# A change to a kernel

A Trainium2 kernel in raw Bass for eight cores. Each change is traced through the code before it is run; then its result is given, and at the end why.

## The inputs

From the reference program:

~~~python
kernel_name = 'mk_adj_resnorm_d4_adj_r2_98d504'
~~~

The reference program's inputs, by name, type and shape, before any split over the cores:

~~~text
x: float32 [2048, 512]
adj: float32 [2048, 2048]
L1_gnn_rel_pair_index: int32 [10000, 2]
L1_gnn_Wq: float32 [512, 512]
L1_gnn_bq: float32 [512]
L1_gnn_Wk: float32 [512, 512]
L1_gnn_bk: float32 [512]
L2_gnn_adj_scaling_factor: float32 []
L2_gnn_weight: float32 [512, 512]
L2_gnn_wgt_alpha: float32 []
L2_gnn_act_alpha: float32 []
L2_gnn_act_alpha2: float32 []
L3_gnn_W_q: float32 [512, 512]
L3_gnn_b_q: float32 [512]
L3_gnn_W_k: float32 [512, 512]
L3_gnn_b_k: float32 [512]
L3_gnn_W_v: float32 [512, 512]
L3_gnn_b_v: float32 [512]
~~~

## The kernel

This version passes the check below. Parts that the changes do not touch are left out, as marked.

~~~python
from contextlib import ExitStack
import numpy as np
import concourse.bass as bass
import concourse.mybir as mybir
FP32 = mybir.dt.float32
FP16 = mybir.dt.float16
INT32 = mybir.dt.int32
ALU = mybir.AluOpType
ACT = mybir.ActivationFunctionType
AX = mybir.AxisListType
CORES = 8
P = 128
N = 2048
D = 512
T = N // P
OWN = T // CORES
K4 = D // P
HALF = N // 2
HT = HALF // P
# ... lines 20 to 30 left out
MAGIC = 12582912.0
ACT_STEPS = 15.0
# ... lines 33 to 49 left out
CHECKS_SECOND = [(n,) for n in range(4, 14)] + [(14, 15)]
WEIGHTS_AT = (12, 12, 14, 14)
WEIGHT_PARTS = ((0, 0), (0, 1), (1, 0), (1, 1))
VERDICT_AT = 4
CHOICE_AT = 11
Q_AT = 2
T_AT = 3
SCORES_AT = (5, 6)
def ds(i, n):
    return bass.ds(i, n)
def wait_apart(eng, semaphore, n, waited):
    eng.wait_ge(semaphore, n)
    eng.sem_inc(waited, 1)
def convolve(pe, mem, m, b, tiles):
    for k in tiles:
        for h in range(2):
            w = mem.big[:, ds(m, 1), (h * T + k) * P:(h * T + k + 1) * P].rearrange("p a b -> p (a b)")
            last = pe.matmul(mem.psum[:, b, :], w, mem.sup[:, k, :], start=(k == 0 and h == 0),
                             stop=(k == T - 1 and h == 1), skip_group_check=True)
    return last
def load_weights(eng, mem, a):
    for v, n in zip(mem.raw, ("W_q", "W_k", "W_vT")):
        eng.dma_start(v, a[n].rearrange("(k p) d -> p k d", p=P)).then_inc(mem.sem("weights_in"), 16)
def weights_high(act, mem, loaded):
    act.wait_ge(mem.sem("weights_in"), loaded)
    for v, pair in zip(mem.raw, mem.weight_pairs):
        act.activation(pair[:, 0], v, ACT.Copy, scale=S64).then_inc(mem.sem("weights_high"), 1)
def weights_low(dve, mem, pairs_before):
    for i, (v, pair) in enumerate(zip(mem.raw, mem.weight_pairs)):
        dve.wait_ge(mem.sem("weights_high"), pairs_before + i + 1)
        high, low = (pair[:, h].rearrange("p a b -> p (a b)") for h in range(2))
        dve.scalar_tensor_tensor(low, v.rearrange("p a b -> p (a b)"), S64, high, ALU.mult, ALU.subtract)\
            .then_inc(mem.sem("weights_low"), 1)
class Memory:
    def __init__(self, nc, ctx):
        self.nc, self.ctx, self.sems = nc, ctx, {}
        self.big = ctx.enter_context(nc.sbuf_tensor("big", [P, T, 4096], FP16))
        self.arena = ctx.enter_context(nc.sbuf_tensor("arena", [P, ARENA // 4], FP32))
        self.psum = ctx.enter_context(nc.psum_tensor("psum", [P, 8, 512], FP32))
# ... lines 89 to 95 stand in the diff
        self.at = 0
        self.minus_half = self.col()
        self.f_out = self.col()
        self.relation_cols = self.col(13)
        self.at_first = self.at
    def sem(self, name):
        if name not in self.sems:
            self.sems[name] = self.nc.alloc_semaphore(name=name)
        return self.sems[name]
    def clear_sems(self):
        self.nc.clear_and_free_semaphores(list(self.sems.values()))
        self.nc.all_engine_barrier()
# ... lines 108 to 114 stand in the diff
        assert at % 4 == 0 and at + size <= ARENA, (at, size)
        v = self.arena[:, at // 4:(at + size) // 4]
        if dt != FP32:
            v = v.bitcast(dt)
        if len(dims) > 1:
            n = "abcd"[:len(dims)]
            v = v.rearrange(f"p ({' '.join(n)}) -> p {' '.join(n)}", **dict(zip(n, dims)))
        return v
    def bank16(self, b, n=8):
        nb = n // 8
        return self.psum[:, b:b + nb, :].rearrange("p a b -> p (a b)").bitcast(FP16)\
            .rearrange("p (a b) -> p a b", a=n)
def structured(nc, mem, a, x2_dram, rows_dram, out, flag, out_stored, CT, CHUNKS):
    mem.at = mem.at_first
    SLOTS_CHOSEN = (CT - OWN) * P
    OTHERS = T - OWN
    CHUNK = CT * P // CHUNKS
    CJ = CHUNK // P
    scores_at = SCORES_AT[:CHUNKS - 1]
    psum, ident, carve, col = mem.psum, mem.ident, mem.carve, mem.col
    def S(name):
        return mem.sem(f"slots{CT}_{name}")
    flat = mem.big[:].rearrange("p a b -> p (a b)")
    B = flat[:, 0:T * N].rearrange("p (k n) -> p k n", n=N)
    pair_a = flat[:, T * N:T * N + 2 * T * D].rearrange("p (k h d) -> p k h d", h=2, d=D)
    pair_b = flat[:, T * N + 2 * T * D:T * N + 4 * T * D].rearrange("p (k h d) -> p k h d", h=2, d=D)
    v1, v2, v3 = pair_a, pair_b, pair_a
    unread = [pair_b[:, 4 * b:4 * b + 4].rearrange("p k h d -> p (k h d)").bitcast(FP32) for b in range(2)]
    part_sum = [pair_b[:, 8 + n].rearrange("p h d -> p (h d)").bitcast(FP32) for n in range(len(FILLERS))]
    fillers = {job[0][0]: (n, job[-1][2]) for n, job in enumerate(FILLERS)}
    qT = [pair_a[:, T - 2 + b, 0, :].rearrange("p (k c) -> p k c", c=P) for b in range(2)]
    x = carve(0, [T, D], FP32)
    x3 = carve(0, [T, 2, D], FP16)
    stage = [carve(32768 + 8192 * s, [N], FP32) for s in range(SLOTS)]
    wraw = pair_b[:, T - K4:T].rearrange("p k h d -> p (k h d)").bitcast(FP32).rearrange("p (k d) -> p k d", d=D)
    hbuf = [carve(57344 + 2048 * b, [D], FP32) for b in range(2)]
    qbuf, sbuf = carve(61440, [D], FP32), carve(63488, [D], FP32)
    r_row = carve(65536, [N], FP32)
    wq8 = carve(73728, [K4, D], FP16)
    ident_f, r_turned = carve(73728, [P], FP32), carve(74240, [P], FP32)[0:T, :]
    q16 = [carve(77824 + 1024 * b, [D], FP16) for b in range(2)]
# ... lines 156 to 161 left out
    far, place, fits = (carve(69792 + 64 * i, [OTHERS], FP32) for i in range(3))
    d_left, node_ids = carve(69984, [T], FP32), carve(70048, [T], FP32).bitcast(INT32)
    ones = carve(72704, [P], FP16)
    node_of = carve(72960, [CT - OWN], FP32).bitcast(INT32)
    d_sel, d_turned = carve(73056, [CT], FP32), carve(73120, [P], FP32)[0:CT, :]
    d_row = carve(CT * D * 4, [CT * P], FP32)
    gathered = carve((T - K4) * D * 4, [N], FP32)
    wq, wk = carve(32768, [2, K4, D], FP16), carve(40960, [2, K4, D], FP16)
    raw3 = carve(49152, [K4, D], FP32)
    q_pair, t_pair = carve(49152, [2, K4, OWN * P], FP16), carve(53248, [2, K4, OWN * P], FP16)
    rows = [carve(57344 + 4 * CT * P * i, [CT * P], FP32) for i in range(OWN)]
    h3buf = [carve(74752 + 2048 * b, [D], FP32) for b in range(2)]
    smask = [carve(at, [CHUNK], FP16) for at in (78848, 70656, 71680)]
    after = pair_b.rearrange("p k h d -> p (k h d)")
    xT = after[:, 0:2 * K4 * CT * P].rearrange("p (c n) -> p c n", n=CT * P)
    free = 2 * K4 * CT * P
    bT = [after[:, free + N * b:free + N * (b + 1)].rearrange("p (k c) -> p k c", c=P) for b in range(2)]
    b_slots = [after[:, free + 2 * N:free + 3 * N], carve(66560, [N], FP16)]
    free += 3 * N
    tmp = [after[:, free + 2 * OWN * P * b:free + 2 * OWN * P * (b + 1)].bitcast(FP32) for b in range(2)]
    def late(at, dims, dt):
        size = int(np.prod(dims)) * (1 if dt == FP16 else 2)
        assert at // 2 + size <= T * N
        v = flat[:, at // 2:at // 2 + size]
        v = v.bitcast(FP32) if dt == FP32 else v
        n = "abc"[:len(dims)]
        return v.rearrange(f"p ({' '.join(n)}) -> p {' '.join(n)}", **dict(zip(n, dims))) if len(dims) > 1 else v
    p_pair = [late(4 * CT * P * i, [2, CT * P], FP16) for i in range(OWN)]
    pT = [late(4 * CT * P * (OWN + i), [2, CT, P], FP16) for i in range(OWN)]
    wv_raw, wv = late(18432, [K4, D], FP32), late(26624, [2, K4, D], FP16)
    bv_raw, bv = late(34816, [D], FP32)[0:1, :], late(49152, [2, D], FP16)[0:1]
    att = [late(36864 + 2048 * i, [D], FP32) for i in range(OWN)]
    att_pair = [late(40960 + 2048 * i, [2, D], FP16) for i in range(OWN)]
    attT = [late(45056 + 2048 * i, [2 * K4, P], FP16) for i in range(OWN)]
    a_diag, r, d64, y_scale, e, dz = (col(T) for _ in range(6))
    row_sum, count, beta, miss, f_col = (col(T) for _ in range(5))
    alpha, newton, asym, lone = e, f_col, dz, a_diag
    deg = col()
# ... lines 200 to 205 stand in the diff
    b_q, b_k, b_k_pair = (row_sum[:, 0:K4], row_sum[:, K4:2 * K4],
                          row_sum[:, 2 * K4:3 * K4].bitcast(FP16).rearrange("p (h k) -> p h k", h=2))
    f_sel, fits_all = r[:, 0:CT], e[:, 0:1]
    ci, tops = y_scale[:, 0:2], e[:, 1:1 + CHUNKS * OWN]
    top_early, bias_early, bias_last, top = (dz[:, OWN * i:OWN * (i + 1)] for i in range(4))
    below, weight = dz[:, 4 * OWN:6 * OWN], dz[:, 6 * OWN:8 * OWN]
    totals = beta[:, 0:CHUNKS * OWN]
    total, part_total, inv, early_scale, last_scale = (a_diag[:, OWN * i:OWN * (i + 1)] for i in range(5))
    good_rows, top_good = wstats[:, T + 1:T + 2], wstats[:, T + 2:T + 4]
    def landed(n):
        return 16 * sum(2 if i < T else 1 for i in range(n % SLOTS, n + 1, SLOTS))
    CHECK = T
    LOADS = CHECK + 2 * T
    def turned_slot(i):
        return stage[(CHECK + 2 * i) % SLOTS][:, i * P:N]
    def plain_slot(i):
        return stage[(CHECK + 2 * i + 1) % SLOTS][:, i * P:N]
    def slot_free(n):
        if n < T:
            return [("row_sum", n + 1), ("B_made", n + 1)]
        i, plain = divmod(n - CHECK, 2)
        return [("miss" if plain else "asym", i + 1)]
    SECOND, THIRD = HT, HT + T
    FIRST_BANKS = (0, 1, 2, 4, 5, 6, 7, 0)
    def bank(s):
        if s < 0:
            return RESIDENT
        if s < SECOND:
            return FIRST_BANKS[s]
        return s % 3 if s < THIRD else (s - THIRD) % 2
    def bank_free(s):
        if s >= THIRD:
            m = s - THIRD
            return ("h_made", T - 1 + m) if m < 2 else ("h3_made", m - 1)
        if s < 0:
            return "part_sum", len(FILLERS)
        if s < SECOND + 3:
            users = [b for b in range(HT)] + [bank(n) for n in range(SECOND)]
# ... lines 244 to 250 left out
    EARLY = OWN * (CHUNKS - 1)
# ... lines 252 to 256 left out
    with nc.Block() as block:
# ... lines 258 to 306 left out
        @block.gpsimd
        def _(pool):
            jump_ahead(pool)
            step = [0]
            def chained(ins):
                step[0] += 1
                ins.then_inc(S("pool_chain"), 1)
                pool.wait_ge(S("pool_chain"), step[0])
            pool.memset(mem.minus_half, -0.5).then_inc(S("setup"), 1)
            pool.memset(ident[:], 0.0).then_inc(S("setup"), 1)
            pool.memset(mem.mean_matrix[:], 1.0 / P).then_inc(S("setup"), 1)
            pool.wait_ge(S("setup"), 3)
            pool.affine_select(out=ident[:], in_=ident[:], compare_op=ALU.not_equal, fill=1.0, base=0,
                               pattern=[[-1, P]], channel_multiplier=1).then_inc(S("setup"), 1)
            pool.wait_ge(S("diag_in"), 16)
            chained(pool.tensor_scalar(a_diag, a_diag, 1e-12, None, ALU.max))
            chained(pool.tensor_tensor(r, a_diag, mem.minus_half.to_broadcast([P, T]), ALU.pow))
            chained(pool.tensor_tensor(newton, r, r, ALU.mult))
            chained(pool.tensor_tensor(newton, newton, a_diag, ALU.mult))
            chained(pool.tensor_scalar(newton, newton, -0.5, 1.5, ALU.mult, ALU.add))
            pool.tensor_tensor(r, r, newton, ALU.mult).then_inc(S("r_made"), 1)
            pool.wait_ge(S("r_made"), 1)
            chained(pool.tensor_tensor(d64, a_diag, r, ALU.mult))
            chained(pool.tensor_scalar(y_scale, d64, 1.0 / S64, None, ALU.mult))
            pool.tensor_scalar(d64, d64, S64, None, ALU.mult).then_inc(S("d_made"), 1)
            pool.wait_ge(S("d_made"), 1)
            for k in range(T):
                c = slice(k, k + 1)
                pool.wait_ge(S("row_sum"), k + 1)
                chained(pool.tensor_scalar(deg, row_sum[:, c], 1.0, None, ALU.add))
                chained(pool.tensor_tensor(e[:, c], deg, mem.minus_half, ALU.pow))
                pool.tensor_tensor(dz[:, c], e[:, c], d64[:, c], ALU.mult).then_inc(S("dz"), 1)
                pool.wait_ge(S("dz"), k + 1)
            chained(pool.tensor_tensor(beta, e, r, ALU.mult))
            chained(pool.tensor_tensor(alpha, a_diag, e, ALU.mult))
            chained(pool.tensor_tensor(lone, row_sum, a_diag, ALU.subtract))
            pool.tensor_scalar(beta, beta, S64, None, ALU.mult).then_inc(S("u_scales"), 1)
            pool.wait_ge(S("w_var"), 1)
            pool.tensor_tensor(wtmp[2], wvar, mem.minus_half, ALU.pow).then_inc(S("w_rstd"), 1)
# ... lines 346 to 353 stand in the diff
                        .then_inc(S("choice_setup"), 1)
                    pool.memset(ones, 1.0).then_inc(S("choice_setup"), 1)
                    pool.iota(node_ids, pattern=[[P, T]], base=0, channel_multiplier=1).then_inc(S("choice_setup"), 1)
                    pool.memset(lower, 1.0).then_inc(S("choice_setup"), 1)
                    pool.wait_ge(S("choice_setup"), 4)
                    pool.affine_select(out=lower, in_=lower, compare_op=ALU.is_gt, fill=0.0, base=0,
                                       pattern=[[1, P]], channel_multiplier=-1).then_inc(S("choice_setup"), 1)
            def gather(t):
                if t >= CT:
                    return
                if t > OWN:
                    pool.wait_ge(S("b_slots"), t - OWN)
                pool.indirect_dma_start(gathered, None, a["adjT"],
                                        bass.IndirectOffsetOnAxis(ap=node_of[:, t - OWN:t - OWN + 1], axis=0))\
                    .then_inc(S("gathered"), 16)
            def x2_again(t):
                if t >= CT:
                    return
                pool.indirect_dma_start(x[:, t, :], None, x2_dram,
                                        bass.IndirectOffsetOnAxis(ap=node_of[:, t - OWN:t - OWN + 1], axis=0))\
                    .then_inc(S(f"x2_in{t}"), 16)
            pool.wait_ge(S("node_of"), 1)
            pool.wait_ge(S("h_made"), T)
            gather(OWN)
            gather(OWN + 1)
            for b in range(2):
                pool.wait_ge(S(f"x2_stored{b}"), 16 * (T // 2))
            x2_again(OWN)
            for m in range(CT + OWN):
                pool.wait_ge(S("aggr"), T + m + 1)
                chained(pool.tensor_scalar(ve, mv[:, 1:2], EPS if m < CT else S64 * S64 * EPS, None, ALU.add))
                pool.tensor_tensor(g, ve, mem.minus_half, ALU.pow).then_inc(S("rstd"), 1)
                pool.wait_ge(S("rstd"), T + m + 1)
                gather(m + OWN + 2)
                x2_again(m + OWN + 1)
        @block.scalar
        def _(act):
            jump_ahead(act)
            def summed(k):
# ... lines 393 to 395 left out
                act.activation(unread[k % 2], stage[k % SLOTS], ACT.Copy, accum_out=row_sum[:, k:k + 1])\
                    .then_inc(S("row_sum"), 1)
            def v1_high(k):
                act.wait_ge(S("dz"), k + 1)
                act.activation(v1[:, k, 0, :], x[:, k, :], ACT.Copy, scale=dz[:, k:k + 1]).then_inc(S("v1_high"), 1)
            def v2_high(i):
                act.wait_ge(S("w_made"), i + 1)
                if i == T - K4:
                    act.wait_ge(S("wq8"), 1)
                act.activation(v2[:, i, 0, :], hbuf[i % 2], ACT.Copy, scale=alpha[:, i:i + 1])\
                    .then_inc(S("v2_high"), 1)
            def squared(i):
                part = plain_slot(i)
                act.wait_ge(S("rho"), i + 1)
                act.activation(part, part, ACT.Square, bias=mem.minus_half).then_inc(S("squared"), 1)
                act.wait_ge(S("squared"), i + 1)
                act.activation(part, part, ACT.Square, bias=minus_quarter, accum_out=miss[:, i:i + 1])\
                    .then_inc(S("miss"), 1)
            act.wait_ge(S("setup"), 4)
            act.activation(quarter, mem.minus_half, ACT.Square).then_inc(S("quarter"), 1)
            act.wait_ge(S("quarter"), 1)
            act.activation(minus_quarter, quarter, ACT.Copy, scale=-1.0).then_inc(S("quarter"), 1)
            for k in range(T):
                summed(k)
                v1_high(k)
            act.wait_ge(S("quarter"), 2)
            for i in range(T):
                v2_high(i)
                if i - 1 in CHECKS_FIRST:
                    squared(CHECKS_FIRST[i - 1])
            def qT_out(m):
                act.wait_ge(S("qT_psum"), m + 1)
                if m >= 2:
                    act.wait_ge(S("sup_psum"), m - 1)
                act.activation(qT[m % 2], mem.bank16(4 + m % 2)[:, 0:K4, :], ACT.Copy).then_inc(S("qT_made"), 1)
            def support(m):
                act.wait_ge(S("sup_psum"), m + 1)
                if m >= 1:
                    act.wait_ge(S("v3_low"), m)
                act.activation(sbuf, psum[:, 6 + m % 2, :], ACT.Relu, scale=c_sup).then_inc(S("s_a"), 1)
            def v3_high(m):
                act.wait_ge(S("s_c"), m + 1)
                act.activation(v3[:, m, 0, :], sbuf, ACT.Copy, scale=d64[:, m:m + 1]).then_inc(S("v3_high"), 1)
            def weight_high(n, half):
# ... lines 440 to 452 stand in the diff
                if m >= 2:
                    support(m - 2)
                if 0 < m <= len(CHECKS_SECOND):
                    for n in CHECKS_SECOND[m - 1]:
                        squared(n)
                if m >= 2:
                    v3_high(m - 2)
                for part, at in zip(WEIGHT_PARTS, WEIGHTS_AT):
                    if m == at:
# ... lines 462 to 467 stand in the diff
            support(T - 1)
            v3_high(T - 1)
            def turned(t, n):
                if t >= CT:
                    return
                number = (t - OWN) * ROUNDS + n
                act.wait_ge(S("bT_psum"), number + 1)
                if n == 0 and t >= OWN + 2:
                    act.wait_ge(S("p3_done"), t - 1)
                    act.wait_ge(S("rows_made"), OWN * (t - 1))
                part = slice(T // ROUNDS * n, T // ROUNDS * (n + 1))
                act.activation(bT[t % 2][:, part, :], mem.bank16(6 + n), ACT.Copy).then_inc(S("b_turned"), 1)
            def x3_high(m):
                act.wait_ge(S("x3_made"), m + 1)
                act.activation(x3[:, m, 0, :], h3buf[m % 2], ACT.Copy).then_inc(S("x3_high"), 1)
            def xT_out(m):
                act.wait_ge(S("xT_psum"), m + 1)
                act.activation(xT[:, :, m * P:(m + 1) * P], mem.bank16(3), ACT.Copy).then_inc(S("xT_made"), 1)
            def high_of(pair, made, high, n):
                act.wait_ge(S(made), n + 1)
                act.activation(pair[:, 0, n, :], tmp[n % 2], ACT.Copy).then_inc(S(high), 1)
            for n in range(ROUNDS):
                turned(OWN, n)
            def numerators(n):
                i, c = UNITS[n]
                part = rows[i][:, c * CHUNK:(c + 1) * CHUNK]
                act.wait_ge(S("bias"), i + 1 if n < EARLY else OWN + i + 1)
                bias = (bias_early if n < EARLY else bias_last)[:, i:i + 1]
                act.activation(part, part, ACT.Exp, bias=bias, scale=1.0 / ZS,
                               accum_out=totals[:, CHUNKS * i + c:CHUNKS * i + c + 1]).then_inc(S("exp"), 1)
                act.wait_ge(S("exp"), n + 1)
                act.activation(p_pair[i][:, 0, c * CHUNK:(c + 1) * CHUNK], part, ACT.Copy).then_inc(S("p_high"), 1)
            x3_high(0)
            for m in range(OWN, CT):
                if m > OWN:
                    x3_high(m - 1)
                if m == Q_AT + 1:
                    for n in range(K4):
# ... lines 506 to 520 left out
                if m == CT - 1:
                    act.wait_ge(S("wv_in"), 16)
                    act.activation(wv[:, 0], wv_raw, ACT.Copy, scale=S64).then_inc(S("wv_high"), 1)
                    act.wait_ge(S("bv_in"), 16)
                    act.activation(bv[:, 0, :], bv_raw, ACT.Copy, scale=S64).then_inc(S("bv_high"), 1)
# ... lines 526 to 530 left out
            act.activation(weight, below, ACT.Exp, scale=1.0 / ZS).then_inc(S("weight"), 1)
            def attended_early(i):
                act.wait_ge(S("pv_early"), i + 1)
                act.wait_ge(S("scales"), 1)
                act.activation(att[i], psum[:, 6 + i, :], ACT.Copy, scale=early_scale[:, i:i + 1])\
                    .then_inc(S("att_early"), 1)
            def att_high(i):
                act.wait_ge(S("att"), i + 1)
                act.activation(att_pair[i][:, 0, :], att[i], ACT.Copy).then_inc(S("att_high"), 1)
            def attT_out(i, h):
                n = 2 * i + h
                act.wait_ge(S("attT_psum"), n + 1)
                act.activation(attT[i][:, K4 * h:K4 * (h + 1), :], mem.bank16(attT_bank[n])[:, 0:K4, :], ACT.Copy)\
# ... lines 544 to 551 left out
        def _(dve):
            jump_ahead(dve)
            step = [0]
            def chained(ins):
                step[0] += 1
                ins.then_inc(S("dve_chain"), 1)
                dve.wait_ge(S("dve_chain"), step[0])
# ... lines 559 to 571 left out
            def first_out(i):
                w = hbuf[i % 2]
# ... lines 574 to 584 left out
            def v2_low(i):
                dve.wait_ge(S("v2_high"), i + 1)
                dve.scalar_tensor_tensor(v2[:, i, 1, :], hbuf[i % 2], alpha[:, i:i + 1], v2[:, i, 0, :],
# ... lines 588 to 602 left out
            def weight_steps():
# ... lines 604 to 611 left out
                dve.tensor_scalar(wq8, wraw, MAGIC, MAGIC, ALU.add, ALU.subtract).then_inc(S("wq8"), 1)
            def constants():
                dve.wait_ge(S("scalars_in"), 16)
                chained(dve.reciprocal(r_act, act_alpha))
                chained(dve.tensor_scalar(r_steps, r_act, ACT_STEPS, None, ALU.mult))
                chained(dve.reciprocal(wtmp[1], act_alpha2))
                chained(dve.tensor_scalar(wtmp[0], act_alpha, 1.0 / ACT_STEPS, 1.0 / WGT_STEPS, ALU.mult, ALU.mult))
# ... lines 619 to 623 left out
                chained(dve.tensor_scalar(mem.f_out, wtmp[2], 1.0 / (ACT_STEPS * S64 * S64), None, ALU.mult))
# ... lines 625 to 638 left out
            dve.wait_ge(S("setup"), 4)
            dve.tensor_copy(ident_f, ident[:]).then_inc(S("ident_f"), 1)
            b_rows(0)
            dve.wait_ge(S("r_psum"), 1)
            dve.tensor_copy(r_turned, psum[0:T, HT - 1, 0:P]).then_inc(S("r_turned"), 1)
            v1_low(0)
            for k in range(1, T):
                b_rows(k)
                v1_low(k)
                if k == 2:
                    constants()
                for n, job in enumerate(FILLERS):
                    if job[-1][3] == k - 1:
                        part_out(n)
            dve.wait_ge(S("u_scales"), 1)
            first_out(0)
            for i in range(1, HT):
                first_out(i)
                v2_low(i - 1)
            v2_low(HT - 1)
            out_scales()
            weight_mean()
            for i in range(HT, T):
                first_out(i)
                if i == HT + 4:
                    weight_steps()
                v2_low(i)
                if i == HT + 2:
                    weight_deviation()
                if i in CHECKS_FIRST:
                    symmetric(CHECKS_FIRST[i])
                    scaled(CHECKS_FIRST[i])
            def moments(buf, made, n):
                dve.wait_ge(S(made), n + 1)
                chained(dve.bn_stats(stats, buf))
                dve.bn_aggr(mv, stats).then_inc(S("aggr"), 1)
            def summed_up(m):
                h = hbuf[m % 2]
                dve.wait_ge(S("p2_done"), m + 1)
                if m >= OWN + 2:
# ... lines 679 to 695 stand in the diff
                dve.tensor_scalar(sbuf, sbuf, MAGIC, MAGIC, ALU.add, ALU.subtract).then_inc(S("s_c"), 1)
            def v3_low(m):
                dve.wait_ge(S("v3_high"), m + 1)
                dve.scalar_tensor_tensor(v3[:, m, 1, :], sbuf, d64[:, m:m + 1], v3[:, m, 0, :], ALU.mult,
                                         ALU.subtract).then_inc(S("v3_low"), 1)
            def d_in_parts():
                dve.wait_ge(S("choice_setup"), 5)
                chained(dve.tensor_copy(slot_numbers, iota))
                dve.tensor_copy(ident_f2, ident[:]).then_inc(S("ident_f"), 1)
                chained(dve.tensor_copy(d_parts[:, :, 0], d64))
                chained(dve.tensor_tensor(d_left, d64, d_parts[:, :, 0], ALU.subtract))
                chained(dve.tensor_copy(d_parts[:, :, 1], d_left))
                chained(dve.tensor_tensor(d_left, d_left, d_parts[:, :, 1], ALU.subtract))
                chained(dve.tensor_copy(d_parts[:, :, 2], d_left))
                dve.tensor_copy(d_parts[:, :, 3], node_ids).then_inc(S("d_parts"), 1)
            def nearness():
                dve.wait_ge(S("neighbours"), 1)
                found = psum[:, 3, 0:OTHERS]
                chained(dve.tensor_scalar(far, found, 0.5, FAR, ALU.is_lt, ALU.mult))
                dve.tensor_scalar(near, found, 0.5, None, ALU.is_gt).then_inc(S("near"), 1)
            def placed():
                dve.wait_ge(S("places"), 1)
                chained(dve.tensor_tensor(place, psum[:, 3, 0:OTHERS], far, ALU.add))
                chained(dve.tensor_scalar(fits, place, SLOTS_CHOSEN - 0.5, None, ALU.is_lt))
                chained(dve.tensor_scalar(far, place, FAR - 0.5, None, ALU.is_gt))
                chained(dve.tensor_tensor(fits, fits, far, ALU.max))
                chained(dve.tensor_reduce(fits_all, fits, axis=AX.X, op=ALU.min))
            def choice(b):
                if b:
                    dve.wait_ge(S("d_slots"), b)
                for n in range(BATCH * b, min(BATCH * (b + 1), OTHERS)):
                    end = min(SLOTS_CHOSEN, P * (n + 1))
                    last = dve.tensor_scalar(one_hot[n % BATCH][:, 0:end], slot_numbers[:, 0:end], place[:, n:n + 1],
                                             None, ALU.is_equal)
                last.then_inc(S("one_hot"), 1)
            def slot_scales():
                dve.wait_ge(S("d_slots"), BATCHES)
                d_slots = psum[:, 3, 0:4 * (CT - OWN)].rearrange("p (t q) -> p t q", q=4)
# ... lines 734 to 777 left out
            for m in range(T):
# ... lines 779 to 784 left out
                quantised(m)
# ... lines 786 to 818 left out
            def x3_made(m):
# ... lines 820 to 838 left out
                dve.wait_ge(S("rstd"), T + m + 1)
                dve.tensor_scalar(h, h, mv[:, 0:1], g, ALU.subtract, ALU.mult).then_inc(S("x3_made"), 1)
# ... lines 841 to 877 left out
            def scored(c, i):
# ... lines 879 to 884 left out
                dve.tensor_tensor_reduce(out=part, in0=part, in1=smask[c // (CHUNKS - 1) * (i + 1)], scale=1.0,
# ... lines 886 to 888 left out
            def bias_of(bias, largest):
                dve.tensor_scalar(bias, largest, -1.0 / ZS, float(np.log(PSCALE)), ALU.mult, ALU.add)\
                    .then_inc(S("bias"), 1)
# ... lines 892 to 978 left out
            def finished(i):
# ... lines 980 to 986 left out
                dve.bn_aggr(mv, stats).then_inc(S("aggr"), 1)
                dve.wait_ge(S("rstd"), T + CT + i + 1)
                dve.tensor_scalar(att[i], att[i], mv[:, 0:1], g, ALU.subtract, ALU.mult).then_inc(S("out_made"), 1)
# ... lines 990 to 1003 left out
        def _(pe):
# ... lines 1005 to 1059 left out
            def turn_q(m):
                pe.wait_ge(S("q16"), m + 1)
                if m >= 2:
                    pe.wait_ge(S("qT_made"), m - 1)
                for k in range(K4):
                    last = pe.transpose(mem.bank16(4 + m % 2)[:, k, :], q16[m % 2][:, k * P:(k + 1) * P], ident[:])
                last.then_inc(S("qT_psum"), 1)
# ... lines 1067 to 1210 left out
            def turn_p(n):
# ... lines 1212 to 1215 left out
                elif n == 1:
# ... lines 1217 to 1314 left out
def propagation(nc, mem, a, x1_dram):
    big, psum, ident, S, carve = mem.big, mem.psum, mem.ident, mem.sem, mem.carve
# ... lines 1317 to 1326 left out
    hbuf = carve(57344, [D], FP32)
    x1buf = [carve(69632 + 2048 * b, [D], FP32) for b in range(2)]
    col = mem.col
    sum_m, sum_a, sum_t = col(T), col(T), col(T)
    dz, dm = col(T), col(T)
    deg = [col() for _ in range(4)]
    stats, mv, rs1 = col(6), col(2), col()
    wstats, wmv, wmean, wvar, wscale, wtmp = col(24), col(2), col(), col(), col(), [col() for _ in range(4)]
    r_act, c_sup = col(), col()
    sums_scale, diagonal = col(), col()
# ... lines 1337 to 1346 left out
    with nc.Block() as block:
# ... lines 1348 to 1392 left out
        def _(pool):
            pool.memset(ident[:], 0.0).then_inc(S("setup"), 1)
            pool.memset(mem.mean_matrix[:], 1.0 / P).then_inc(S("setup"), 1)
            pool.memset(mem.minus_half, -0.5).then_inc(S("setup"), 1)
# ... lines 1397 to 1401 left out
            def degree(k, b):
# ... lines 1403 to 1417 left out
                pool.tensor_tensor(deg[2], deg[0], mem.minus_half, ALU.pow).then_inc(S("deg_e"), 1)
# ... lines 1419 to 1426 left out
            pool.tensor_tensor(wtmp[2], wvar, mem.minus_half, ALU.pow).then_inc(S("w_rstd"), 1)
            for m in range(0, T):
                wait_apart(pool, S("aggr1"), m + 1, S("waited_pool"))
                pool.tensor_scalar(deg[0], mv[:, 1:2], EPS, None, ALU.add).then_inc(S("ve1"), 1)
                pool.wait_ge(S("ve1"), m + 1)
                pool.tensor_tensor(rs1, deg[0], mem.minus_half, ALU.pow).then_inc(S("rstd1"), 1)
        @block.scalar
        def _(act):
            def m_high(k, b, src, n):
                act.wait_ge(S("m_sum"), n)
                act.wait_ge(S("m_free"), n)
                act.activation(mpair[b][:, 0, :], src[:, 0, :], ACT.Copy, scale=S64).then_inc(S("m_high"), 1)
            def z_high(k, b, n, xn):
                act.wait_ge(S(f"x_in{b}"), xn)
                act.wait_ge(S("m_free"), n)
                act.activation(zpair[b][:, 0, :], xbuf[b], ACT.Copy, scale=dz[:, ds(k, 1)]).then_inc(S("z_high"), 1)
            def rows_first(k, b4):
                c, b = ds(k, 1), b4 % 2
                act.wait_ge(S(f"rows_in{b}"), (k - b) * 16 + 32)
                act.activation(rows[b][:, 1, :], rows[b][:, 1, :], ACT.Copy, scale=SUMS, accum_out=sum_t[:, c])
                act.activation(rows[b][:, 0, :], rows[b][:, 0, :], ACT.Copy, scale=SUMS,
                               accum_out=sum_a[:, c]).then_inc(S("sums_at"), 1)
                act.wait_ge(S(f"rows0_in{b4}"), (k - b4) * 8 + 32)
                act.activation(regions(0, 0, k), blocks(rows0[b4][:, 1, :]), ACT.Copy, scale=S64).then_inc(S("t_high"), 1)
# ... lines 1451 to 1461 left out
            def u_high(half):
                def one(j):
# ... lines 1464 to 1467 left out
                    act.activation(u[:, 0, HT * half + j, :], psum[:, j, :], ACT.Copy,
                                   scale=dm[:, HT * half + j:HT * half + j + 1]).then_inc(S("u_high"), 1)
# ... lines 1470 to 1472 left out
            def t_high(k, b4):
                act.wait_ge(S(rows2_in[b4]), rows2_count(k, b4))
                act.activation(regions(0, 1, k), blocks(rows2[b4][:, 1, :]), ACT.Copy, scale=S64).then_inc(S("t_high"), 1)
# ... lines 1476 to 1492 left out
        def _(dve):
# ... lines 1494 to 1499 left out
            def chained(ins):
                step[0] += 1
                ins.then_inc(S("w_chain"), 1)
                dve.wait_ge(S("w_chain"), step[0])
            act_alpha, wgt_alpha, act_alpha2, adj_scale = (mem.scal[:, i:i + 1] for i in range(4))
            def quantise_weight():
# ... lines 1506 to 1524 left out
                chained(dve.tensor_scalar(wraw, wraw, WGT_STEPS, MAGIC, ALU.mult, ALU.add))
                dve.tensor_scalar(wq8, wraw, MAGIC, None, ALU.subtract).then_inc(S("wq8"), 1)
                dve.wait_ge(S("wq8"), 1)
            def constants():
                chained(dve.reciprocal(r_act, act_alpha))
                chained(dve.reciprocal(wtmp[1], act_alpha2))
                chained(dve.tensor_scalar(wtmp[0], act_alpha, 1.0 / ACT_STEPS, 1.0 / WGT_STEPS, ALU.mult, ALU.mult))
# ... lines 1532 to 1536 left out
                chained(dve.tensor_scalar(mem.f_out, wtmp[2], 1.0 / (ACT_STEPS * S64), None, ALU.mult))
# ... lines 1538 to 1627 left out
            def normed(m, b):
# ... lines 1629 to 1631 left out
                dve.scalar_tensor_tensor(hbuf, psum[:, b, :], 1.0 / (S64 * S64), xbuf[b], ALU.mult,
# ... lines 1633 to 1636 left out
                dve.bn_stats(stats, hbuf).then_inc(S("stats1"), 1)
                wait_apart(dve, S("stats1"), n, S("waited_dve"))
                dve.bn_aggr(mv, stats).then_inc(S("aggr1"), 1)
                dve.wait_ge(S("rstd1"), n)
                dve.wait_ge(S(f"x1_kept{b}"), (m - b) * 8 + 16)
                dve.tensor_scalar(x1buf[b], hbuf, mv[:, 0:1], rs1, ALU.subtract, ALU.mult).then_inc(S("x1_made"), 1)
# ... lines 1643 to 1696 left out
def relation_attention(nc, mem, a, x1_dram, x2_dram, r_act, c_sup):
    big, psum, ident, S, carve = mem.big, mem.psum, mem.ident, mem.sem, mem.carve
# ... lines 1699 to 1714 left out
    hbuf, qbuf = carve(49152, [D], FP32), carve(51200, [D], FP32)
# ... lines 1716 to 1720 left out
    top, total, inv, stats, mv, ve, rstd = (mem.relation_cols[:, i:j] for i, j in
# ... lines 1722 to 1728 left out
    with nc.Block() as block:
# ... lines 1730 to 1762 left out
        def _(pool):
            for i in range(0, T):
                wait_apart(pool, S("turn"), at(i, AFTER + 6), S("waited_pool"))
                pool.tensor_scalar(ve, mv[:, 1:2], EPS, None, ALU.add).then_inc(S("turn"), 1)
                pool.wait_ge(S("turn"), at(i, AFTER + 7))
                pool.tensor_tensor(rstd, ve, mem.minus_half, ALU.pow).then_inc(S("turn"), 1)
        @block.scalar
        def _(act):
            act.wait_ge(S("turn"), 5)
            for k in range(K4):
                for b in range(2):
                    act.wait_ge(S("relation_x1T"), 2 * k + b + 1)
                    last = act.activation(x1T[:, k, HALF * b:HALF * (b + 1)],
                                          psum[:, 2 * b:2 * b + 2, :].rearrange("p a b -> p (a b)"), ACT.Copy)
# ... lines 1777 to 1779 left out
            for i in range(0, T):
                for h in range(HEADS):
                    act.wait_ge(S("turn"), at(i, HEAD + 9 * h + 5))
                    act.activation(score, score, ACT.Exp, bias=top, accum_out=total).then_inc(S("turn"), 1)
                act.wait_ge(S("turn"), at(i, AFTER + 1))
                act.activation(sharesT.rearrange("p a b -> p (a b)"),
                               psum[:, 4:8, :].rearrange("p a b -> p (a b)"), ACT.Copy).then_inc(S("turn"), 1)
                act.wait_ge(S("turn"), at(i, AFTER + 15))
                act.activation(qT, mem.bank16(2), ACT.Copy).then_inc(S("turn"), 1)
            for k in range(0, T):
                act.wait_ge(S("turn"), k * 3 + (END + 1))
                act.activation(big[:, :, ds(k * P, P)], rows.rearrange("p (a b) -> p a b", b=P), ACT.Copy,
                               scale=S64).then_inc(S("turn"), 1)
            weights_high(act, mem, 48)
        @block.vector
        def _(dve):
# ... lines 1796 to 1811 left out
            for i in range(0, T):
# ... lines 1813 to 1834 left out
                for h in range(HEADS):
# ... lines 1836 to 1848 left out
                    dve.tensor_scalar(ve, inv, 1.0 / HEADS, None, ALU.mult).then_inc(S("turn"), 1)
                    dve.wait_ge(S("turn"), at(i, first + 8))
                    if h == 0:
                        dve.tensor_scalar(shares, score, ve, None, ALU.mult).then_inc(S("turn"), 1)
                    else:
                        dve.scalar_tensor_tensor(shares, score, ve, shares, ALU.mult, ALU.add).then_inc(S("turn"), 1)
                dve.wait_ge(S("turn"), at(i, AFTER + 3))
                dve.tensor_tensor(hbuf, psum[:, 0, :], x1[:, ds(i, 1), :].rearrange("p a b -> p (a b)"), ALU.add)\
                    .then_inc(S("turn"), 1)
                dve.wait_ge(S("turn"), at(i, AFTER + 4))
                dve.bn_stats(stats, hbuf).then_inc(S("turn"), 1)
                wait_apart(dve, S("turn"), at(i, AFTER + 5), S("waited_dve"))
                dve.bn_aggr(mv, stats).then_inc(S("turn"), 1)
                dve.wait_ge(S("turn"), at(i, AFTER + 8))
                dve.tensor_scalar(x2buf, hbuf, mv[:, 0:1], rstd, ALU.subtract, ALU.mult).then_inc(S("turn"), 1)
                dve.wait_ge(S("turn"), at(i, AFTER + 10))
                dve.tensor_scalar(qbuf, x2buf, r_act, 1.0, ALU.mult, ALU.min).then_inc(S("turn"), 1)
                dve.wait_ge(S("turn"), at(i, AFTER + 11))
                dve.tensor_scalar(qbuf, qbuf, ACT_STEPS, MAGIC, ALU.mult, ALU.add).then_inc(S("turn"), 1)
                dve.wait_ge(S("turn"), at(i, AFTER + 12))
                dve.tensor_scalar(qpair[:, 0, :], qbuf, MAGIC, None, ALU.subtract).then_inc(S("turn"), 1)
                dve.wait_ge(S("turn"), at(i, AFTER + 13))
                dve.scalar_tensor_tensor(qpair[:, 1, :], qbuf, MAGIC, qpair[:, 0, :], ALU.subtract, ALU.subtract)\
# ... lines 1872 to 1875 left out
                dve.tensor_scalar(sbuf, sbuf, 1.0, ACT_STEPS, ALU.min, ALU.mult).then_inc(S("turn"), 1)
                dve.wait_ge(S("turn"), at(i, AFTER + 19))
                dve.tensor_scalar(sup[:, ds(i, 1), :].rearrange("p a b -> p (a b)"), sbuf, MAGIC, MAGIC, ALU.add,
# ... lines 1879 to 1945 left out
def attention(nc, mem, a, x2_dram, out):
    big, psum, ident, S, carve = mem.big, mem.psum, mem.ident, mem.sem, mem.carve
# ... lines 1948 to 1954 left out
    hbuf = carve(69632, [D], FP32)
    x3pair = [carve(71680, [2, D], FP16), carve(75776, [2, D], FP16)]
    v_sum = carve(73728, [D], FP32)
    t_sum = [v_sum, hbuf]
# ... lines 1959 to 1965 left out
    mem.at = 15
    col = mem.col
    biases = col(2 * K4)
    bias_high, bias_low = (col(K4).bitcast(FP16) for _ in range(2))
    gk, c0, tmpc = col(K4), col(), col(K4)
    ci, ci_part = col(T), col(T)
    biases64 = col(2 * K4)
    bqk_sum = col()
    stats, mv, ve, rstd = col(6), col(2), col(), col()
    top, bias, total, inv = col(2), col(2), col(2), col(2)
# ... lines 1976 to 1983 left out
    with nc.Block() as block:
# ... lines 1985 to 2006 left out
        def _(pool):
            def inverse_deviation(n, made, ve_sem, rstd_sem):
                wait_apart(pool, S(made), n, S("waited_pool"))
                pool.tensor_scalar(ve, mv[:, 1:2], EPS, None, ALU.add).then_inc(S(ve_sem), 1)
                pool.wait_ge(S(ve_sem), n)
                pool.tensor_tensor(rstd, ve, mem.minus_half, ALU.pow).then_inc(S(rstd_sem), 1)
# ... lines 2013 to 2017 left out
        def _(act):
            def x_side(m, b):
                act.wait_ge(S("x3_made"), m + 1)
                act.wait_ge(S("xT_psum"), m + 1)
                act.activation(x3pair[b][:, 0, :], x3[:, ds(m, 1), :].rearrange("p a b -> p (a b)"),
                               ACT.Copy).then_inc(S("x3_high"), 1)
            x_side(0, 0)
            x_side(1, 1)
            for k in range(K4):
                act.wait_ge(S("g_psum"), k + 1)
                act.activation(g[:, 0, k, :], psum[:, 4 + k, :], ACT.Copy, scale=1.0 / S64).then_inc(S("g_high"), 1)
            act.wait_ge(S("small_psum"), 1)
            act.activation(wv[:, 0, :, :], wvt, ACT.Copy, scale=S64).then_inc(S("wv_high"), 1)
            def v_high(m):
                act.wait_ge(S("v_sum"), m + 1)
                act.activation(value(ds(m, 1), 0), v_sum, ACT.Copy, scale=S64).then_inc(S("v_high"), 1)
            def xT_out(m):
                act.wait_ge(S("xT_psum"), m + 3)
                act.activation(big[:, ds(m, 1), 0:1024].rearrange("p a (k c) -> p (a k) c", c=P),
                               mem.bank16(2), ACT.Copy).then_inc(S("xT_made"), 1)
# ... lines 2038 to 2042 left out
            def turned_out(c):
                for e in range(K4):
                    act.wait_ge(S("t_sum"), c * K4 + e + 1)
                    act.activation(tT(slice(4 * c, 4 * c + 4), 0, e),
                                   t_sum[e % 2].rearrange("p (a b) -> p a b", b=P), ACT.Copy).then_inc(S("t_high4"), 1)
# ... lines 2048 to 2052 left out
            def numerators(i, b, parts=1):
                act.wait_ge(S("bias"), i + 1)
                act.activation(rows[b], rows[b], ACT.Exp, bias=bias[:, b:b + 1], scale=1.0 / ZS,
# ... lines 2056 to 2058 left out
                for h in range(parts):
                    half = slice(h * N // parts, (h + 1) * N // parts)
                    act.activation(ppair[b][:, 0, half], rows[b][:, half], ACT.Copy).then_inc(S("p_high"), 1)
            def evacuate(i, b):
                for q in range(2):
# ... lines 2064 to 2066 left out
                    act.activation(pT(b, 0, slice(8 * q, 8 * q + 8)), mem.bank16(4 + q), ACT.Copy)\
                        .then_inc(S("pT_high"), 1)
            def weighted(i, b):
                act.wait_ge(S("pv"), i + 3)
                act.wait_ge(S("inv"), i + 1)
                act.activation(attended[b], psum[:, 7, :], ACT.Relu, scale=inv[:, b:b + 1]).then_inc(S("relu"), 1)
# ... lines 2073 to 2079 left out
        def _(dve):
# ... lines 2081 to 2086 left out
            def convolved(m, b):
# ... lines 2088 to 2091 left out
                dve.scalar_tensor_tensor(hbuf, psum[:, b, :], mem.f_out, x2in[b], ALU.mult, ALU.add)\
# ... lines 2093 to 2096 left out
                dve.bn_stats(stats, hbuf).then_inc(S("stats3"), 1)
                wait_apart(dve, S("stats3"), n, S("waited_dve"))
                dve.bn_aggr(mv, stats).then_inc(S("aggr3"), 1)
                dve.wait_ge(S("rstd3"), n)
                dve.tensor_scalar(xm, hbuf, mv[:, 0:1], rstd, ALU.subtract, ALU.mult).then_inc(S("x3_made"), 1)
# ... lines 2102 to 2177 left out
            def maximum(i, b):
# ... lines 2179 to 2181 left out
                dve.tensor_tensor_reduce(out=rows[b], in0=rows[b], in1=mask, scale=1.0, scalar=-3.0e38,
                                         op0=ALU.add, op1=ALU.max, accum_out=top[:, b:b + 1]).then_inc(S("top"), 1)
                dve.wait_ge(S("top"), i + 1)
                dve.tensor_scalar(bias[:, b:b + 1], top[:, b:b + 1], -1.0 / ZS, float(np.log(PSCALE)), ALU.mult,
                                  ALU.add).then_inc(S("bias"), 1)
# ... lines 2187 to 2204 left out
            def finished(i, b):
# ... lines 2206 to 2212 left out
                dve.bn_aggr(mv, stats).then_inc(S("aggr4"), 1)
                dve.wait_ge(S("rstd4"), n)
                dve.tensor_scalar(xi, attended[b], mv[:, 0:1], rstd, ALU.subtract, ALU.mult).then_inc(S("out_made"), 1)
# ... lines 2216 to 2226 left out
        def _(pe):
# ... lines 2228 to 2283 left out
            def turn_x(c):
                for e in range(K4):
                    if c:
                        pe.wait_ge(S("t_sum"), (c - 1) * K4 + e + 1)
                    elif e == 2:
# ... lines 2289 to 2300 left out
            def scores(i, first=False):
                for c in range(4):
# ... lines 2303 to 2305 left out
                    elif c % 2 == 0:
# ... lines 2307 to 2352 left out
    mem.at = mem.at_first
# ... lines 2354 to 2359 left out
def gnn_stack(nc, a, out):
    with ExitStack() as ctx:
        mem = Memory(nc, ctx)
# ... lines 2363 to 2366 left out
        flag = ctx.enter_context(nc.sbuf_tensor("flag", [1, 1], INT32))
# ... lines 2368 to 2425 left out
~~~

## The check

Each version is built for the chip and then run in the instruction-level simulator with its race detector on. The run must end, and the outputs must be finite and agree with the reference within bounds. A version can fail by a data race, a semaphore race, a deadlock, NaN or inf, wrong values, a read of memory that it has not written, or a refusal by the build. The simulator fills memory that was never written with NaN and refuses most reads of bytes that still belong to an earlier tile.

## Change 1, to the kernel above

~~~diff
--- before.py
+++ after.py
@@ -89,7 +89,7 @@
         self.ident = ctx.enter_context(nc.sbuf_tensor("ident", [P, P], FP16))
         self.mean_matrix = ctx.enter_context(nc.sbuf_tensor("mean_matrix", [P, P], FP32))
         self.scal = ctx.enter_context(nc.sbuf_tensor("scal", [P, 4], FP32))
-        self.small = ctx.enter_context(nc.sbuf_tensor("small", [P, 260], FP32))
+        self.small = ctx.enter_context(nc.sbuf_tensor("small", [P, 264], FP32))
         self.sup = self.carve(32768, [T, D], FP16)
         self.raw = [self.carve(8192 * i, [K4, D], FP32) for i in range(3)]
         self.weight_pairs = [self.carve(at, [2, K4, D], FP16) for at in (57344, 24576)]
@@ -108,7 +108,7 @@
         self.sems = {}
     def col(self, n=1):
         self.at += n
-        assert self.at <= 260
+        assert self.at <= 264
         return self.small[:, self.at - n:self.at]
     def carve(self, at, dims, dt):
         size = int(np.prod(dims)) * (2 if dt == FP16 else 4)
@@ -200,6 +200,7 @@
     stats, mv, ve, g = col(6), col(2), col(), col()
     wstats, wmv, wmean, wvar, wscale, wtmp = col(24), col(2), col(), col(), col(), [col() for _ in range(4)]
     r_act, r_steps, c_sup = col(), col(), col()
+    g2, shift, g_steps = [col(), col()], [col(), col()], col()
     rho_sum = col(T)
     quarter, minus_quarter = col(), col()
     good, good_all = wstats[:, 0:T], wstats[:, T:T + 1]
@@ -346,8 +347,13 @@
             for m in range(T):
                 pool.wait_ge(S("aggr"), m + 1)
                 chained(pool.tensor_scalar(ve, mv[:, 1:2], 1.0 + EPS / 4.0, EPS * EPS / 4.0, ALU.mult, ALU.add))
-                pool.tensor_tensor(g, ve, mem.minus_half, ALU.pow).then_inc(S("rstd"), 1)
+                if m >= 2:
+                    pool.wait_ge(S("x2_made"), m - 1)
+                chained(pool.tensor_tensor(g2[m % 2], ve, mem.minus_half, ALU.pow))
+                pool.tensor_tensor(g_steps, g2[m % 2], r_steps, ALU.mult).then_inc(S("rstd"), 1)
+                pool.tensor_scalar(shift[m % 2], mv[:, 0:1], g2[m % 2], -1.0, ALU.mult, ALU.mult).then_inc(S("shift"), 1)
                 pool.wait_ge(S("rstd"), m + 1)
+                pool.wait_ge(S("shift"), m + 1)
                 if m == CHOICE_AT - 1:
                     pool.wait_ge(S("rho"), T)
                     pool.iota(iota, pattern=[[1, SLOTS_CHOSEN]], base=0, channel_multiplier=0)\
@@ -440,13 +446,24 @@
                 act.wait_ge(S("raw3_in"), 16 * (n + 1))
                 part = slice(2 * half, 2 * half + 2)
                 act.activation((wk, wq)[n][:, 0, part], raw3[:, part], ACT.Copy, scale=S64).then_inc(S("w3_high"), 1)
+            def quantised(m):
+                act.wait_ge(S("q_steps"), m + 1)
+                if m >= 2:
+                    act.wait_ge(S("qT_psum"), m - 1)
+                act.activation(q16[m % 2], qbuf, ACT.Copy, bias=-MAGIC).then_inc(S("q16"), 1)
             def x2_store(m):
+                x2 = x[:, m, :] if m < OWN else hbuf[m % 2]
+                act.wait_ge(S("shift"), m + 1)
+                act.wait_ge(S("q_wide"), m + 1)
+                act.activation(x2, hbuf[m % 2], ACT.Identity, bias=shift[m % 2], scale=g2[m % 2])\
+                    .then_inc(S("x2_made"), 1)
                 act.wait_ge(S("x2_made"), m + 1)
                 act.dma_start(x2_dram[m * P:(m + 1) * P, :], x[:, m, :] if m < OWN else hbuf[m % 2])\
                     .then_inc(S(f"x2_stored{m % 2}"), 16)
             act.wait_ge(S("constants"), 1)
             for m in range(T):
                 if m:
+                    quantised(m - 1)
                     x2_store(m - 1)
                 if m >= 2:
                     qT_out(m - 2)
@@ -462,6 +479,7 @@
                         weight_high(*part)
             qT_out(T - 2)
             support(T - 2)
+            quantised(T - 1)
             x2_store(T - 1)
             v3_high(T - 2)
             qT_out(T - 1)
@@ -679,17 +697,17 @@
                     dve.wait_ge(S(f"x2_stored{m % 2}"), 16 * (m // 2))
                 dve.scalar_tensor_tensor(h, psum[:, bank(SECOND + m), :], y_scale[:, m:m + 1], x[:, m, :], ALU.mult,
                                          ALU.add).then_inc(S("h_made"), 1)
+                if m:
+                    dve.wait_ge(S("shift"), m)
                 moments(h, "h_made", m)
             def quantised(m):
-                x2 = x[:, m, :] if m < OWN else hbuf[m % 2]
                 dve.wait_ge(S("rstd"), m + 1)
-                dve.tensor_scalar(x2, hbuf[m % 2], mv[:, 0:1], g, ALU.subtract, ALU.mult)\
-                    .then_inc(S("x2_made"), 1)
-                dve.wait_ge(S("x2_made"), m + 1)
-                chained(dve.tensor_scalar(qbuf, x2, r_steps, ACT_STEPS, ALU.mult, ALU.min))
-                if m >= 2:
-                    dve.wait_ge(S("qT_psum"), m - 1)
-                dve.tensor_scalar(q16[m % 2], qbuf, MAGIC, MAGIC, ALU.add, ALU.subtract).then_inc(S("q16"), 1)
+                if m:
+                    dve.wait_ge(S("q16"), m)
+                dve.tensor_scalar(qbuf, hbuf[m % 2], mv[:, 0:1], g_steps, ALU.subtract, ALU.mult)\
+                    .then_inc(S("q_wide"), 1)
+                dve.wait_ge(S("q_wide"), m + 1)
+                dve.tensor_scalar(qbuf, qbuf, ACT_STEPS, MAGIC, ALU.min, ALU.add).then_inc(S("q_steps"), 1)
             def support(m):
                 dve.wait_ge(S("s_a"), m + 1)
                 chained(dve.tensor_scalar(sbuf, sbuf, 1.0, ACT_STEPS, ALU.min, ALU.mult))
~~~

### Trace

1. The hunks in order.
 - `small` and the limit in `col` go from 260 to 264 columns.
 - New columns: `g2` (2), `shift` (2), `g_steps` (1).
 - Pool: each trip now makes `g2[m % 2]`, `g_steps` (increments `rstd`) and `shift[m % 2]` (increments `shift`). It waits on `x2_made` for m >= 2.
 - ACT: a new `quantised(m)` turns `qbuf` into `q16[m % 2]`. `x2_store(m)` now first makes x2 from `hbuf[m % 2]`. Calls are placed in the loop and in the tail.
 - DVE: `summed_up` waits on `shift` before `moments`. `quantised` no longer makes x2 or `q16`, and makes `qbuf` in two steps.

2. Does the column space suffice? `at_first` is 1 + 1 + 13 = 15. Six `col(T)` and five `col(T)` add 176, giving 191. `deg` gives 192. `stats, mv, ve, g` add 10, giving 202. The weight columns add 24 + 2 + 1 + 1 + 1 + 4 = 33, giving 235. `r_act, r_steps, c_sup` give 238, `rho_sum` 254, `quarter, minus_quarter` 256. Five more give 261, at most 264. Sixteen more bytes per partition are small. It fits.

3. Are the operands legal? Pool `tensor_scalar` and `pow` touch only SBUF columns. ACT takes a per-partition bias and scale under `ACT.Identity`, which the Trainium skill allows as pointer operands, and an immediate `-MAGIC` under `ACT.Copy`. No operand is in PSUM for Pool. `q16` is SBUF, so fp16 output is fine. Nothing to refuse shows here.

4. Values. The old result was round(min(x2·r_steps, 15)). The new one is (h − mean)·(g2·r_steps), min 15, plus MAGIC, then minus MAGIC on ACT. `qbuf` is fp32, so the rounding happens at the write of `qbuf`, and scale·in + bias with scale 1 is exact. x2 is h·g2 − mean·g2, the same within rounding. The values hold.

5. Are `mv` and `g_steps` overwritten early? At m = 1 DVE runs `dve.wait_ge(S("shift"), m)` with 1 before `moments`, so Pool has read `mv` of m = 0. `shift` comes after `g_steps` on Pool, and Pool waits for both. DVE's read of `mv` and `g_steps` at m is closed by `dve.wait_ge(S("q_wide"), m + 1)` before the next aggregate lets Pool rewrite `g_steps`. At m = 15 the counts are `rstd` 16 and `shift` 16; the later loop asks `rstd` T + m + 1, so that base is unchanged.

6. Are `g2` and `shift` overwritten while ACT reads them? At m = 2 Pool waits `x2_made` >= 1, raised by ACT's read of `g2[0]` and `shift[0]`. At m = 15 it waits for 14, which covers m = 13. Both columns are closed by that wait.

7. `qbuf` and `q16`. DVE's first write at m = 1 waits `q16` >= 1, so ACT has read the previous `qbuf`. ACT waits `q_steps` m + 1, and at m >= 2 `qT_psum` m − 1, so PE has read `q16[m % 2]`. Closed.

8. `hbuf`. Formerly DVE itself made x2 from `hbuf[m % 2]`, with `dve.wait_ge(S("x2_made"), m + 1)`. Both are removed from DVE. Now ACT reads: `act.activation(x2, hbuf[m % 2], ACT.Identity, ...)`. The next writer of that half is `summed_up(m + 2)`. Its guard is `if m >= OWN + 2:` followed by the wait on `x2_stored`, with OWN = 16 // 8 = 2, so it acts from m = 4. For m = 4 it asks 16·2 = 32 on `x2_stored0`, so the stores of 0 and 2 have landed and the ACT reads too. For m = 15 it asks 16·7 on `x2_stored1`, covering 13.

9. What orders the writes at m = 2 and 3? For m = 2 the reader is `x2_store(0)`, in ACT's trip m = 1, after `quantised(0)`. DVE's last printed wait on ACT before `summed_up(2)` is in `quantised(1)`: `dve.wait_ge(S("q16"), m)` with 1. That value is raised by ACT's `quantised(0)`, which stands in front of `x2_store(0)`. It proves nothing of the later read.

10. Can another path supply it? Pool's `x2_made` wait at m = 2 comes after `aggr` 3, which follows the write of h(2). The new `shift` wait stands after the write in the text and at m = 2 proves nothing of ACT's read. `p2_done` 3 comes from PE's second convolution, whose printed hooks are earlier users of its bank. ACT's first later signals, `q16` 2 and `s_a` 1, belong to trip 2. DVE's loop lines and PE's order are left out; no printed line makes `summed_up(2)` wait for one of them.

11. For m = 3, `quantised(2)` waits `q16` >= 2, raised before `x2_store(1)`. Its Pool input proves `x2_made` 1 only. So the read of `hbuf[1]` at m = 1 is uncovered too, unless a left-out call of `support(0)` lies between, since `s_a` 1 follows `x2_store(1)`.

12. Deadlock? In trip m ACT's `quantised(m - 1)` needs DVE's trip m − 1, and DVE's `quantised(m)` needs that ACT step: no cycle in the loop. The tail puts `support(T - 2)` before `quantised(T - 1)`. If PE turned q of 15 before its support product of 14, PE would wait for `q16` 16 while ACT waits for `sup_psum` 15. PE's order is left out, so this stays open.

13. `x[:, m, :]` for m < 2 is now written by ACT; its first DVE reader in printed form is far later, behind `s_a` of later tiles, which follow on ACT's strict FIFO after its own `x2_made` wait. No suspicion remains there.

14. Weighing: the unordered pair of ACT's read of `hbuf[0]` in `x2_store(0)` and DVE's write of it in `summed_up(2)` is the firmest finding, since the guard starts at m = 4 and was sufficient only while DVE was the reader. The tail deadlock is second, depending on unseen lines. The forecast is a data race on `hbuf`.

Verdict before the run: it fails with a data race (chance of passing: 23 in 100).

### Result

The version failed with a data race.

~~~text
RaceCondition: Single-core race (core 0)
WRITE(arena) without proper synchronization with prior op READ(arena) which is Activation instruction #60, but this WRITE is only synchronized with Activation instructions through #59.
Prior Instruction I-755 : ACT Activation wait:S[slots8_q_wide]>=1 out=[dt.float32@arena_set:[[19968, 128], [1, 512]]] in=[dt.float32@arena_set+14336:[[19968, 128], [1, 512]], dt.float32@small_set+240:[[264, 128], [1, 1]], dt.float32@small_set+238:[[264, 128], [1, 1]], 0] func=ActivationFunctionType.Identity  update:S[slots8_x2_made]++1
Current Instruction I-1467 : DVE TensorScalarPtr wait:S[slots8_p2_done]>=3 out=[dt.float32@arena_set+14336:[[19968, 128], [1, 512]]] in=[dt.float32@psum_set+512:[[4096, 128], [1, 512]], dt.float32@small_set+65:[[264, 128], [1, 1]], dt.float32@arena_set+1024:[[19968, 128], [1, 512]]] op0=AluOpType.mult reverse0=False op1=AluOpType.add reverse1=False apply_transpose=False is_tensor_scalar_addr=False is_scalar_tensor_tensor=True is_tensor_tensor_scan=False negate_second_output=False  update:S[slots8_h_made]++1
~~~

## Trying a fix

Steps 8 and 9 found it. I-755, Activation #60, reads `hbuf[0]` (arena 14336) in `x2_store(0)`; I-1467 is `summed_up(2)`'s write there, synchronized only through #59. The cure is a wait for `x2_made` m - 1 from m = 2, which also covers step 11's `hbuf[1]`.

~~~diff
--- before.py
+++ after.py
@@ -696,4 +696,6 @@
                 if m >= OWN + 2:
                     dve.wait_ge(S(f"x2_stored{m % 2}"), 16 * (m // 2))
+                if m >= 2:
+                    dve.wait_ge(S("x2_made"), m - 1)
                 dve.scalar_tensor_tensor(h, psum[:, bank(SECOND + m), :], y_scale[:, m:m + 1], x[:, m, :], ALU.mult,
                                          ALU.add).then_inc(S("h_made"), 1)
~~~

Count m - 1 of `x2_made` is raised by `x2_store(m - 2)`, the last ACT read of that half of `hbuf`, so m = 2 and 3 are closed. That store needs `q_wide` and `shift` m - 1, both of tile m - 2, so a cycle in the loop is unlikely. The left-out call order and the tail, where `support(T - 2)` stands before `quantised(T - 1)`, could still hide a deadlock. Chance of passing: 80 in 100.

The patched version passed the check.

The run confirms that the message's race is gone and that no deadlock shows, but it was not run on a chip. The patch cures the fault. From m = 4 the new wait is redundant, because `x2_stored` already implies the read is done. It gives up only the unsafe overlap at m = 2. No run tested m = 3 alone.

## Why change 1 failed

A semaphore covers nothing that its engine issues after raising it, so `q16` from `quantised(0)` cannot cover the read that ACT issues next. Before the change DVE read `hbuf` itself and waited `x2_made` in `quantised(m)`, which let the refill guard start at m = 4. A chip has the same gap: the Trainium skill's overview says engines synchronise only through semaphores. Whether timing lets DVE overtake is not run.

The trace in hindsight. The forecast was right, by the reported cause. Steps 8 and 9 decided it. Step 10 rested partly on left-out DVE and PE lines; the message settles it, since `p2_done` >= 3 brought no later ACT instruction. Step 11's m = 3 doubt has no run of its own; the patch covers that trip as well. Step 12's tail deadlock, left open on unseen PE order, is settled: the patched version keeps that tail and passes. Recounted: 261 columns, `rstd` 16, stores 32 at m = 4 and 112 at m = 15. One sentence of step 10 is false: after `x2_store(0)`, ACT's trip m = 1 goes on to `squared(4)`, since `CHECKS_SECOND[0]` is (4,), and that raises `squared` and `miss`, so `q16` 2 and `s_a` 1 are not ACT's first later signals. The step's conclusion stands, because the message shows that no later ACT signal ordered the write. Step 13 names a later DVE reader of `x[:, m, :]` as printed, but the only printed DVE read is in `summed_up(m)`, before ACT's write and ordered before it by ACT's wait for `q_wide` m + 1; any later DVE reader stands in left-out lines.

To carry over. When a buffer's read moves to another engine, recheck every later refill of that buffer from the first reuse, including trips that a guard skips because the old reader was the writing engine itself; a semaphore raised by the instruction before the read does not cover the read.
